# An engine-level gate on the Pool queue ahead of the edge-row gathers in the edge block

A Trainium2 kernel in raw Bass, reviewed for correctness before it was run.

## The reference

~~~python
import numpy as np
import jax
import jax.numpy as jnp
def _softmax(x, axis=-1):
    return jax.nn.softmax(x, axis=axis)
def _gelu(x):
    return jax.nn.gelu(x, approximate=True)
def _silu(x):
    return jax.nn.silu(x)
def _sigmoid(x):
    return jax.nn.sigmoid(x)
def _layernorm(x, axis=-1, eps=1e-05):
    m = jnp.mean(x, axis=axis, keepdims=True)
    v = jnp.var(x, axis=axis, keepdims=True)
    return (x - m) / jnp.sqrt(v + eps)
def _scatter_add(tgt, idx, src, axis=0):
    return tgt.at[idx].add(src)
def _segment_sum(src, seg, n):
    return jax.ops.segment_sum(src, seg, n)
kernel_name = 'mk_gnn_resnorm_d1_gnn_r8_23a17b'
def setup_inputs(seed: int=0):
    np.random.seed(seed)
    _w = jnp.asarray
    def _rec_inputs():
        import jax
        import jax.numpy as jnp
        _gk = jax.random.key(seed)
        x = -0.000202 + 1 * jax.random.normal(jax.random.fold_in(_gk, 1), (12500, 160), jnp.float32)
        src = jax.random.randint(jax.random.fold_in(_gk, 2), (400000,), 0, 12500, jnp.int32)
        dst = jax.random.randint(jax.random.fold_in(_gk, 3), (400000,), 0, 12500, jnp.int32)
        _o = jnp.argsort(dst, stable=True)
        src = src[_o]
        dst = dst[_o]
        edge_attr_4 = 0.0012443 + 1.0001 * jax.random.normal(jax.random.fold_in(_gk, 12), (400000, 4), jnp.float32)
        edge_attr_64 = 0.000127647 + 1.00004 * jax.random.normal(jax.random.fold_in(_gk, 13), (400000, 64), jnp.float32)
        node_vec1 = jax.random.uniform(jax.random.fold_in(_gk, 14), (12500, 1), jnp.float32, 0.0, 1)
        return (x, src, dst, edge_attr_4, edge_attr_64, node_vec1)
    x, src, dst, edge_attr_4, edge_attr_64, node_vec1 = _rec_inputs()
    def _L0_gnn_setup():
        import jax, jax.numpy as jnp
        import numpy as np
        N, E = (5000, 80000)
        S_IN, V_IN = (64, 32)
        S_MID, V_MID = (96, 128)
        S_OUT, V_OUT = (96, 32)
        R = 64
        FC_HID = 64
        W_NUMEL = 64 + 64 + 32 + 32 + 32
        NUM_NEIGHBORS = 16.0
        def _inv(d):
            return 1.0 / jnp.sqrt(jnp.float32(d))
        def _forward(node_features, node_attr, edge_attr, edge_scalars, lin1_ws, lin1_wv, fc_w1, fc_w2, sc_ws, sc_wv, lin2_ws, lin2_wv, edge_src, edge_dst):
            n = node_features.shape[0]
            s = node_features[:, :S_IN]
            v = node_features[:, S_IN:].reshape(n, V_IN, 3)
            a = node_attr
            sc_s = s @ sc_ws * a * _inv(S_IN)
            sc_v = jnp.einsum('nci,cd->ndi', v, sc_wv) * a[:, :, None] * _inv(V_IN)
            h_s = s @ lin1_ws * a * _inv(S_IN)
            h_v = jnp.einsum('nci,cd->ndi', v, lin1_wv) * a[:, :, None] * _inv(V_IN)
            hid = jax.nn.silu(edge_scalars @ fc_w1 * _inv(R))
            w = hid @ fc_w2 * _inv(FC_HID)
            w1, w2, w3, w4, w5 = jnp.split(w, [64, 128, 160, 192], axis=-1)
            es = h_s[edge_src]
            ev = h_v[edge_src]
            e0 = edge_attr[:, :1]
            e1 = edge_attr[:, 1:4]
            m_s1 = w1 * es * e0
            m_s2 = w4 * jnp.einsum('eci,ei->ec', ev, e1) * _inv(3)
            m_v1 = (w2 * es)[:, :, None] * e1[:, None, :]
            m_v2 = w3[:, :, None] * ev * e0[:, :, None]
            m_v3 = w5[:, :, None] * jnp.cross(ev, e1[:, None, :]) * _inv(2)
            mid_s = jnp.concatenate([m_s1, m_s2], axis=-1)
            mid_v = jnp.concatenate([m_v1, m_v2, m_v3], axis=1)
            inv_nn = 1.0 / jnp.sqrt(jnp.float32(NUM_NEIGHBORS))
            agg_s = jax.ops.segment_sum(mid_s, edge_dst, num_segments=n) * inv_nn
            agg_v = jax.ops.segment_sum(mid_v, edge_dst, num_segments=n) * inv_nn
            o_s = agg_s @ lin2_ws * a * _inv(S_MID)
            o_v = jnp.einsum('nci,cd->ndi', agg_v, lin2_wv) * a[:, :, None] * _inv(V_MID)
            pre_s = sc_s + o_s
            pre_v = sc_v + o_v
            scalars = jax.nn.silu(pre_s[:, :64])
            gates = jax.nn.sigmoid(pre_s[:, 64:96])
            gated = gates[:, :, None] * pre_v
            return jnp.concatenate([scalars, gated.reshape(n, 3 * V_OUT)], axis=-1)
        key = jax.random.key(seed)
        ks = jax.random.split(key, 13)
        return {'node_features': jax.random.normal(ks[0], (N, S_IN + 3 * V_IN), jnp.float32), 'node_attr': jnp.ones((N, 1), jnp.float32), 'edge_src': jax.random.randint(ks[1], (E,), 0, N), 'edge_dst': jax.random.randint(ks[2], (E,), 0, N), 'edge_attr': jax.random.normal(ks[3], (E, 4), jnp.float32), 'edge_scalars': jax.random.normal(ks[4], (E, R), jnp.float32), 'lin1_ws': jax.random.normal(ks[5], (S_IN, S_IN), jnp.float32), 'lin1_wv': jax.random.normal(ks[6], (V_IN, V_IN), jnp.float32), 'fc_w1': jax.random.normal(ks[7], (R, FC_HID), jnp.float32), 'fc_w2': jax.random.normal(ks[8], (FC_HID, W_NUMEL), jnp.float32), 'sc_ws': jax.random.normal(ks[9], (S_IN, S_OUT), jnp.float32), 'sc_wv': jax.random.normal(ks[10], (V_IN, V_OUT), jnp.float32), 'lin2_ws': jax.random.normal(ks[11], (S_MID, S_OUT), jnp.float32), 'lin2_wv': jax.random.normal(ks[12], (V_MID, V_OUT), jnp.float32)}
    _L0_gnn_all = _L0_gnn_setup()
    _L0_gnn_in = {k: v for k, v in _L0_gnn_all.items() if k in ('lin1_ws', 'lin1_wv', 'fc_w1', 'fc_w2', 'sc_ws', 'sc_wv', 'lin2_ws', 'lin2_wv')}
    del _L0_gnn_all
    return {'x': x, 'src': src, 'dst': dst, 'edge_attr_4': edge_attr_4, 'edge_attr_64': edge_attr_64, 'node_vec1': node_vec1, 'L0_gnn_lin1_ws': _L0_gnn_in['lin1_ws'], 'L0_gnn_lin1_wv': _L0_gnn_in['lin1_wv'], 'L0_gnn_fc_w1': _L0_gnn_in['fc_w1'], 'L0_gnn_fc_w2': _L0_gnn_in['fc_w2'], 'L0_gnn_sc_ws': _L0_gnn_in['sc_ws'], 'L0_gnn_sc_wv': _L0_gnn_in['sc_wv'], 'L0_gnn_lin2_ws': _L0_gnn_in['lin2_ws'], 'L0_gnn_lin2_wv': _L0_gnn_in['lin2_wv']}
def reference(x, src, dst, edge_attr_4, edge_attr_64, node_vec1, L0_gnn_lin1_ws, L0_gnn_lin1_wv, L0_gnn_fc_w1, L0_gnn_fc_w2, L0_gnn_sc_ws, L0_gnn_sc_wv, L0_gnn_lin2_ws, L0_gnn_lin2_wv):
    import jax
    import jax.numpy as jnp
    def _L0_gnn_ref(node_features, node_attr, edge_src, edge_dst, edge_attr, edge_scalars, lin1_ws, lin1_wv, fc_w1, fc_w2, sc_ws, sc_wv, lin2_ws, lin2_wv):
        import jax, jax.numpy as jnp
        import numpy as np
        N, E = (5000, 80000)
        S_IN, V_IN = (64, 32)
        S_MID, V_MID = (96, 128)
        S_OUT, V_OUT = (96, 32)
        R = 64
        FC_HID = 64
        W_NUMEL = 64 + 64 + 32 + 32 + 32
        NUM_NEIGHBORS = 16.0
        def _inv(d):
            return 1.0 / jnp.sqrt(jnp.float32(d))
        def _forward(node_features, node_attr, edge_attr, edge_scalars, lin1_ws, lin1_wv, fc_w1, fc_w2, sc_ws, sc_wv, lin2_ws, lin2_wv, edge_src, edge_dst):
            n = node_features.shape[0]
            s = node_features[:, :S_IN]
            v = node_features[:, S_IN:].reshape(n, V_IN, 3)
            a = node_attr
            sc_s = s @ sc_ws * a * _inv(S_IN)
            sc_v = jnp.einsum('nci,cd->ndi', v, sc_wv) * a[:, :, None] * _inv(V_IN)
            h_s = s @ lin1_ws * a * _inv(S_IN)
            h_v = jnp.einsum('nci,cd->ndi', v, lin1_wv) * a[:, :, None] * _inv(V_IN)
            hid = jax.nn.silu(edge_scalars @ fc_w1 * _inv(R))
            w = hid @ fc_w2 * _inv(FC_HID)
            w1, w2, w3, w4, w5 = jnp.split(w, [64, 128, 160, 192], axis=-1)
            es = h_s[edge_src]
            ev = h_v[edge_src]
            e0 = edge_attr[:, :1]
            e1 = edge_attr[:, 1:4]
            m_s1 = w1 * es * e0
            m_s2 = w4 * jnp.einsum('eci,ei->ec', ev, e1) * _inv(3)
            m_v1 = (w2 * es)[:, :, None] * e1[:, None, :]
            m_v2 = w3[:, :, None] * ev * e0[:, :, None]
            m_v3 = w5[:, :, None] * jnp.cross(ev, e1[:, None, :]) * _inv(2)
            mid_s = jnp.concatenate([m_s1, m_s2], axis=-1)
            mid_v = jnp.concatenate([m_v1, m_v2, m_v3], axis=1)
            inv_nn = 1.0 / jnp.sqrt(jnp.float32(NUM_NEIGHBORS))
            agg_s = jax.ops.segment_sum(mid_s, edge_dst, num_segments=n) * inv_nn
            agg_v = jax.ops.segment_sum(mid_v, edge_dst, num_segments=n) * inv_nn
            o_s = agg_s @ lin2_ws * a * _inv(S_MID)
            o_v = jnp.einsum('nci,cd->ndi', agg_v, lin2_wv) * a[:, :, None] * _inv(V_MID)
            pre_s = sc_s + o_s
            pre_v = sc_v + o_v
            scalars = jax.nn.silu(pre_s[:, :64])
            gates = jax.nn.sigmoid(pre_s[:, 64:96])
            gated = gates[:, :, None] * pre_v
            return jnp.concatenate([scalars, gated.reshape(n, 3 * V_OUT)], axis=-1)
        return _forward(node_features, node_attr, edge_attr, edge_scalars, lin1_ws, lin1_wv, fc_w1, fc_w2, sc_ws, sc_wv, lin2_ws, lin2_wv, edge_src, edge_dst)
    x = _layernorm(x + _L0_gnn_ref(x, node_vec1, src, dst, edge_attr_4, edge_attr_64, L0_gnn_lin1_ws, L0_gnn_lin1_wv, L0_gnn_fc_w1, L0_gnn_fc_w2, L0_gnn_sc_ws, L0_gnn_sc_wv, L0_gnn_lin2_ws, L0_gnn_lin2_wv), axis=-1)
    return x
_drawn_inputs = setup_inputs
def setup_inputs(seed=0):
    import zlib
    import numpy as np
    out = dict(_drawn_inputs(seed))
    spreads = {}
    factors = {}
    for name, (base, spread) in spreads.items():
        noise = np.random.default_rng([zlib.crc32(name.encode()), seed]).standard_normal(out[name].shape)
        drawn = base * np.exp(spread * noise) if base else spread * noise
        out[name] = jnp.asarray(drawn.astype(out[name].dtype))
    for name, factor in factors.items():
        out[name] = (out[name] * factor).astype(out[name].dtype)
    return out
~~~

## The kernel before

This version passed the check below.

Parts that the change does not touch are left out, as marked.

~~~python
from contextlib import ExitStack
import numpy as np
import concourse.bass as bass
from concourse import mybir
F32 = mybir.dt.float32
I32 = mybir.dt.int32
ALU = mybir.AluOpType
ACT = mybir.ActivationFunctionType
AX = mybir.AxisListType
ds = bass.ds
P = 128
N, E = 12500, 400000
S, V, HID = 64, 32, 64
F = S + 3 * V
SO = S + V
WN = 2 * S + 3 * V
PW = 14 * V
K4 = 4
AW = F
TW = AW - P
EPS = 1e-5
TILES = 3128
EP = TILES * P
QT = 4
QUADS = TILES // QT
W = 32
W8 = 8
CHECKS = 9
RING = 8
ROUNDS = QUADS // RING
REST = QUADS - ROUNDS * RING
GROUP = 2
PRING = 4
QE = QT * P
CH = QE // 2
E4_ROUNDS = 4
SRC_FIRST = 128
# ... lines 38 to 41 left out
NBLK = (N + P - 1) // P
REAL = -(-E // P)
LAST_REAL = REAL - (QUADS - 1) * QT
EARLY_QUAD = QUADS - 2
SPARE_FREE = QUADS - REST + 2
assert 0 < LAST_REAL <= QT and REST == 6 and ROUNDS == NBLK - 1
LASTN = N - (NBLK - 1) * P
CB = 4
AGG_ROWS = 99 * P
SPARE = N + W
W_ORDER = [(64, 64), (192, 32), (160, 32), (128, 32), (0, 64)]
B5X, B4Z, B2A, B5Y, B2B, B4X, B5Z, B4Y, B3X, B1A = 0, 1, 2, 3, 4, 5, 6, 8, 9, 12
PICK = [(B3X, 1), (B2A, 1), (B5X, 2), (B5X, 1)]
LOW_AT = V * PICK[1][0]
LOW_STEP = V * (PICK[0][0] - PICK[1][0])
HIGH = V * (PICK[2][0] + 5 * PICK[2][1] - 1)
assert LOW_STEP >= AW and HIGH >= V * (PICK[3][0] + 5 * PICK[3][1])
CHUNKS = K4 * F // P
CHUNKED = NBLK // CB * CB
C_W = HID ** -0.5 * 16.0 ** -0.5
C_S = C_W * SO ** -0.5
C_V = C_W * P ** -0.5
# ... lines 64 to 94 left out
def setup_block(nc, io, m):
    with ExitStack() as ctx:
        def sb(name, shape, dt=F32):
            return ctx.enter_context(nc.sbuf_tensor(name, shape, dt))
        def sem(name):
            return ctx.enter_context(nc.semaphore(name))
        SLOTS = 8
# ... lines 102 to 133 left out
        psh = [ctx.enter_context(nc.psum_tensor(f"psh{i}", [P, 2, 512], F32)) for i in range(2)]
        psp = ctx.enter_context(nc.psum_tensor("psp", [P, 512], F32))
        psf = ctx.enter_context(nc.psum_tensor("psf", [P, 512], F32))
# ... lines 137 to 176 left out
        def _(sp):
# ... lines 178 to 202 left out
            sp.wait_ge(m.es_loaded, 16)
        @block.gpsimd
        def _(pool):
            nc.gpsimd.iota(iot[:], pattern=[[1, P]], base=0, channel_multiplier=-1).then_inc(s_iota, 1)
            nc.gpsimd.iota(iotp[:, 0, :], pattern=[[0, P // W8], [1, W8]], base=0, channel_multiplier=0).then_inc(s_iota, 1)
            nc.gpsimd.iota(iotp[:, 1, :], pattern=[[0, K4], [1, K4], [0, W8]], base=0, channel_multiplier=0).then_inc(s_iota, 1)
            nc.gpsimd.iota(iotk[:], pattern=[[1, K4]], base=0, channel_multiplier=0).then_inc(s_iota, 1)
            nc.gpsimd.iota(iotw[:], pattern=[[1, W]], base=0, channel_multiplier=0).then_inc(s_iota, 1)
            nc.gpsimd.iota(iotr[:], pattern=[[P, ROUNDS - 1]], base=P, channel_multiplier=0).then_inc(s_iota, 1)
            nc.gpsimd.iota(m.spare[:], pattern=[[1, 1]], base=SPARE, channel_multiplier=1).then_inc(s_iota, 1)
            for dst, src in loads:
                pool.dma_start(dst, src).then_inc(s_w, 16)
# ... lines 215 to 265 left out
            for n, (part, to, scale) in enumerate(lin2_rows()):
                r, chunk = slice(V * (n % 4), V * (n % 4) + V), m.w5[:, n // 4, :]
                if to is None:
                    last = nc.vector.tensor_scalar(chunk[r, 0:SO], l2s[r, part, :], scale, None, ALU.mult)
                else:
                    last = nc.vector.tensor_scalar(axis(chunk[:, SO:2 * SO], r, to), l2v[r, part, :], scale, None, ALU.mult)
            then(last)
            dve.wait_ge(s_dst, 32)
            nc.vector.tensor_copy(m.base[:], m.dst[0:1, 0:TILES:QT])
            nc.vector.tensor_tensor(m.local[:], m.dst[:], tbase[:], ALU.subtract)
            for j in range(QT):
                r = slice(W * j, W * j + W)
                nc.vector.tensor_tensor(m.off[r, :, 0], tbase[r, j:TILES:QT], tbase[r, 0:TILES:QT], ALU.subtract)
                nc.vector.tensor_tensor(m.off[r, 1:QUADS, 1], tbase[r, j:TILES - QT:QT], tbase[r, QT:TILES:QT], ALU.subtract)
            nc.vector.memset(m.off[:, 0:1, 1], -1e6)
            nc.vector.tensor_tensor(delta[:], tbase[:, QT:TILES:QT], tbase[:, 0:TILES - QT:QT], ALU.subtract)
            nc.vector.tensor_tensor(fence[:], tbase[:, (2 * RING + 1) * QT:TILES:RING * QT], iotr[:], ALU.subtract)
            then(nc.vector.tensor_tensor(
                after[:].rearrange("p (q t) -> p q t", t=QT), m.dst[:, 0:TILES - QT].rearrange("p (q t) -> p q t", t=QT),
                tbase[:, QT:TILES:QT].unsqueeze(2).to_broadcast([P, QUADS - 1, QT]), ALU.subtract))
            nc.vector.tensor_reduce(ext[:, 0:1], m.local[:], AX.X, ALU.max)
            nc.vector.tensor_reduce(ext[:, 1:2], m.local[:], AX.X, ALU.min)
            nc.vector.tensor_reduce(ext[:, 2:3], m.off[:, :, 0], AX.X, ALU.max)
            nc.vector.tensor_reduce(ext[:, 3:4], m.off[:, :, 0], AX.X, ALU.min)
            nc.vector.tensor_reduce(ext[:, 4:5], delta[:], AX.X, ALU.max)
            nc.vector.tensor_reduce(ext[:, 5:6], delta[:], AX.X, ALU.min)
            nc.vector.tensor_reduce(ext[:, 7:8], fence[:], AX.X, ALU.min)
            then(nc.vector.tensor_reduce(ext[:, 6:7], after[:], AX.X, ALU.max))
            def check(n, value, limit, op):
                return nc.vector.tensor_scalar(bad[:, n:n + 1], value, float(limit), None, op)
            check(0, ext[:, 0:1], W8 - 1, ALU.is_gt)
            check(1, ext[:, 1:2], 0, ALU.is_lt)
            check(2, ext[:, 2:3], W - W8, ALU.is_gt)
            check(3, ext[:, 3:4], 0, ALU.is_lt)
            check(4, ext[:, 4:5], W, ALU.is_gt)
            check(5, ext[:, 5:6], 1, ALU.is_lt)
            check(6, ext[:, 6:7], 0, ALU.is_gt)
            check(8, ext[:, 7:8], 0, ALU.is_lt)
            nc.vector.tensor_copy(place[:, 0:1], tbase[:, 0:1])
            nc.vector.tensor_copy(place[:, 2:3], tbase[:, EARLY_QUAD * QT:EARLY_QUAD * QT + 1])
            then(nc.vector.tensor_copy(place[:, 1:2], tbase[:, TILES - QT:TILES - QT + 1]))
            nc.vector.tensor_scalar(place[:, 0:1], place[:, 0:1], 0.0, None, ALU.is_gt)
            nc.vector.tensor_scalar(place[:, 2:3], place[:, 2:3], float((NBLK - 1) * P), None, ALU.is_lt)
            then(nc.vector.tensor_scalar(place[:, 1:2], place[:, 1:2], float(N - W), None, ALU.is_lt))
            nc.vector.tensor_reduce(bad[:, 7:8], place[:], AX.X, ALU.max).then_inc(s_bad, 1)
            dve.wait_ge(s_badn, 1)
            then(nc.vector.tensor_reduce(badn[:], psf[0:1, 0:CHECKS], AX.X, ALU.add))
            then(nc.vector.tensor_copy(m.misses[:], badn[:]))
        @block.tensor
        def _(pe):
            pe.wait_ge(s_ones, 1)
            def keep_warm(columns):
                nc.tensor.matmul(psf[:, 0:columns], ones[:], wide[:, 0:columns], start=True, stop=True)
            for n in range(6):
                keep_warm(512)
            pe.wait_ge(s_lw, 1)
            def out_of(c, b):
                return psh[c % 2][:, b // 2, F * (b % 2):F * (b % 2) + F]
            def chunk(c, i, widths, arrived, free):
                keep_warm(256)
                pe.wait_ge(s_xin[c], arrived)
                for v in range(len(widths) // 2):
                    if free:
                        pe.wait_ge(s_hcp, CB * (SLOTS * i + c - 2) + 2 * v + 2)
                    for b in (2 * v, 2 * v + 1):
                        nc.tensor.matmul(out_of(c, b)[0:widths[b], 0:P], xa[:, c, b * P:b * P + widths[b]], lw1[:], start=True,
                                         stop=True)
                    r = slice(S * v, S * v + S)
                    both = psh[c % 2][:, v, 0:2 * F].rearrange("p (b f) -> p b f", f=F)[:, :, P:F]
                    nc.tensor.matmul(both, xz[r, c, :], lw1z[r, :], start=True, stop=True).then_inc(s_hps, 2)
            for c in range(SLOTS):
                chunk(c, 0, [P] * CB, 32, c >= 2)
                if c == 0:
                    pe.wait_ge(s_row, 1)
                    for n in range(2):
                        ins = nc.tensor.matmul(psp[:, n:n + 1], rowp[:, n, :], ones[0:1, 0:1], start=True, stop=True)
                    ins.then_inc(s_place, 1)
            with pe.Fori(1, rounds) as i:
                for c in range(SLOTS):
                    chunk(c, i, [P] * CB, 32 * (i + 1), True)
            chunk(0, rounds, [P, LASTN], 32 * rounds + 32, True)
            pe.wait_ge(s_bad, 1)
            nc.tensor.matmul(psf[0:1, 0:CHECKS], ones[:, 0:1], bad[:], start=True, stop=True).then_inc(s_badn, 1)
        @block.scalar
        def _(act):
            act.dma_start(m.es[:], io["esP"][:, 0:2 * CH]).then_inc(m.es_loaded, 16)
            act.wait_ge(s_ones, 1)
            nc.scalar.activation(warm[:], ones[:, 0:1], ACT.Silu)
            act.wait_ge(s_a, 32)
            def chunk(c, i, first):
                if not first:
                    act.wait_ge(s_hout[c], 16 * i)
                at = SLOTS * i + c
                for b in range(CB):
                    if b % 2 == 0:
                        act.wait_ge(s_hps, CB * at + b + 2)
                        act.sem_inc(s_tick, 1)
                    nc.scalar.activation(hrow[:, c, b, :], psh[c % 2][:, b // 2, F * (b % 2):F * (b % 2) + F], ACT.Copy,
                                         scale=a_rows[:, ds(at * CB + b, 1)]).then_inc(s_hcp, 1)
                act.wait_ge(s_hcp, CB * (at + 1))
                act.dma_start(m.h[ds(at * (CB * P), CB * P), :].rearrange("(p b) f -> p b f", b=CB),
                              hrow[:, c, :, :]).then_inc(s_hout[c], 16)
            for c in range(SLOTS):
                chunk(c, 0, True)
            with act.Fori(1, rounds) as i:
                for c in range(SLOTS):
                    chunk(c, i, False)
            act.wait_ge(s_hout[0], 16 * rounds)
            done = CB * chunks
            for b, width in enumerate([P, LASTN]):
                act.wait_ge(s_hps, done + 2)
                nc.scalar.activation(hrow[0:width, 0, b, :], psh[0][0:width, 0, F * b:F * b + F], ACT.Copy,
                                     scale=m.a[0:width, done + b:done + b + 1]).then_inc(s_hcp, 1)
            act.wait_ge(s_hcp, done + 2)
            act.dma_start(m.h[done * P:done * P + P, :], hrow[:, 0, 0, :]).then_inc(s_hout[0], 16)
            act.dma_start(m.h[done * P + P:N, :], hrow[0:LASTN, 0, 1, :]).then_inc(s_hout[0], 16)
def edge_block(nc, io, m):
    with ExitStack() as ctx:
        def sb(name, shape, dt=F32):
            return ctx.enter_context(nc.sbuf_tensor(name, shape, dt))
        def sem(name):
            return ctx.enter_context(nc.semaphore(name))
        es, es_loaded = m.es, m.es_loaded
        hid = sb("hid", [P, 2 * CH])
        idx = sb("idx", [P, 1], I32)
        rows = sb("rows", [P, RING * QT, F])
        prod = sb("prod", [P, PRING, QT, PW])
        sel = sb("sel", [P, PRING, QT, K4, W8])
        tsum = sb("tsum", [P, 2, 512])
        shifts = sb("shifts", [P, PRING, 2, K4, W])
        aggsb = sb("aggsb", [P, 2, AW])
        ag = sb("nag", [P, K4 * AW])
        xin = sb("nxin", [P, F + 2 * P])
        turned = sb("turned", [P, CHUNKS, P])
        act_s = sb("act_s", [P, S])
        tanh_g = sb("tanh_g", [P, V])
        vec_s = sb("vec_s", [P, 3 * V])
        yn = sb("yn", [P, F])
        stats = sb("stats", [P, 6])
        aggr = sb("aggr", [P, 2])
        rstd = sb("rstd", [P, 1])
        dstrow = sb("dstrow", [P, P], I32)
        same = sb("same", [P, P])
        before = sb("before", [P, P])
        nbefore = sb("nbefore", [P, 2])
        rowf = sb("rowf", [P, 2])
        row = sb("row", [P, 1], I32)
        gsel = sb("gsel", [P, K4, P])
        gsum = sb("gsum", [P, K4 * AW])
        psw = [ctx.enter_context(nc.psum_tensor(f"psw{b}", [P, QT, 256], F32)) for b in range(2)]
        psx = ctx.enter_context(nc.psum_tensor("psx", [P, 2 * CH], F32))
        pst = ctx.enter_context(nc.psum_tensor("pst_e", [P, 512], F32))
        psd = ctx.enter_context(nc.psum_tensor("psd", [P, 512], F32))
        psg = ctx.enter_context(nc.psum_tensor("psg", [P, 512], F32))
        win = psd[:, 0:W8]
        shift = psd[:, W8:W8 + P]
        hot = psd[:, W8 + P:W8 + 2 * P].rearrange("p (b t w) -> p b t w", b=2, w=W8)
        y, gate = psd[:, W8 + 2 * P:W8 + 2 * P + F], psd[:, W8 + 2 * P + F:W8 + 2 * P + F + V]
        kept = sem("constants_kept")
        e4_loaded = sem("e4_loaded")
        src_loaded = sem("src_loaded")
        hid_summed = sem("hid_summed")
        hid_ready = sem("hid_ready")
        w_ready = sem("w_ready")
        loads_seen = sem("loads_seen")
        stores_seen = sem("stores_seen")
        rows_loaded = [sem(f"rows_loaded{u}") for u in range(RING)]
        pad_cleared = sem("pad_cleared")
        hot_ready = sem("hot_ready")
        prod_ready = sem("prod_ready")
        shifts_ready = sem("shifts_ready")
        tiles_summed = sem("tiles_summed")
        tsum_copied = sem("tsum_copied")
        quad_summed = sem("quad_summed")
        agg_copied = sem("agg_copied")
        agg_stored = [sem(f"agg_stored{b}") for b in range(2)]
        n_in = [sem(f"n_in{c}") for c in range(3)]
        n_turned = sem("n_turned")
        n_freed = sem("n_freed")
        n_lin = sem("n_lin")
        n_gate = sem("n_gate")
        n_mul = sem("n_mul")
        n_res = sem("n_res")
        n_stats = sem("n_stats")
        n_aggr = sem("n_aggr")
        n_var = sem("n_var")
        n_std = sem("n_std")
        n_rstd = sem("n_rstd")
        n_norm = sem("n_norm")
        n_out = sem("n_out")
        n_tick = sem("n_tick")
        g_zero = sem("g_zero")
        g_cleared = sem("g_cleared")
        g_es = sem("g_es")
        g_dst = sem("g_dst")
        g_hid = sem("g_hid")
        g_act = sem("g_act")
        g_w = sem("g_w")
        g_idx = sem("g_idx")
        g_seen = sem("g_seen")
        g_rows = sem("g_rows")
        g_prod = sem("g_prod")
        g_step = sem("g_step")
        g_row = sem("g_row")
        g_sum = sem("g_sum")
        g_copy = sem("g_copy")
        g_added = sem("g_added")
        block = ctx.enter_context(nc.Block())
        def weigh(out, w, vec, blocks, frm, axes, n):
            out = out[:, :, V * blocks[0]:V * blocks[0] + 3 * V * len(blocks)] if len(blocks) > 1 and blocks[1] - blocks[0] == 3 \
                else out[:, :, V * blocks[0]:V * blocks[0] + V * len(blocks)]
            if len(blocks) > 1 and blocks[1] - blocks[0] == 3:
                out = out.rearrange("p t (i s c) -> p t i s c", s=3, c=V)[:, :, :, 0, :]
            else:
                out = out.rearrange("p t (i c) -> p t i c", c=V)
            w_part = w[:, :, frm:frm + V].unsqueeze(2).to_broadcast([P, n, len(blocks), V])
            ev = vec[:, :, S + V * axes.start:S + V * axes.stop].rearrange("p t (i c) -> p t i c", c=V)
            return nc.vector.tensor_tensor(out, w_part, ev, ALU.mult)
        def all_products(out, w, vec, n):
            weigh(out, w, vec, (B5X, B5Y, B5Z), S, range(0, 3), n)
            weigh(out, w, vec, (B4X, B4Y), S + V, range(0, 2), n)
            weigh(out, w, vec, (B4Z,), S + V, range(2, 3), n)
            weigh(out, w, vec, (B3X, B3X + 1, B3X + 2), S + 2 * V, range(0, 3), n)
            w2 = out[:, :, V * B2A:V * B2A + 2 * S].rearrange("p t (b s c) -> p t b s c", s=2, c=V)[:, :, :, 0, :]
            halves = "p t (b c) -> p t b c"
            nc.vector.tensor_tensor(w2, w[:, :, 0:S].rearrange(halves, c=V), vec[:, :, 0:S].rearrange(halves, c=V), ALU.mult)
            return nc.vector.tensor_tensor(out[:, :, V * B1A:V * B1A + S], w[:, :, S + 3 * V:WN], vec[:, :, 0:S], ALU.mult)
        def work_bufs(o, y, yn, small, small2):
            o.y, o.yn = y, yn
            o.act_s, o.vec_s = small[:, 0:S], small[:, S:S + 3 * V]
            o.tanh_g, o.gate, o.stats, o.aggr, o.rstd = (
                small2[:, x:z] for x, z in ((0, V), (V, 2 * V), (2 * V, 2 * V + 6), (2 * V + 6, 2 * V + 8), (2 * V + 8, 2 * V + 9)))
            return o
        def input_bufs(o, sums, inputs, turned_sums):
            o.ag, o.xin, o.turned = sums, inputs, turned_sums
            o.xr, o.xs, o.xv = inputs[:, 0:F], inputs[0:S, F:F + P], inputs[0:3 * V, F + P:F + 2 * P]
            return o
        def psum_bufs(o, four, last, lin):
            o.four, o.last, o.lin = four, last, lin
            return o
        main = psum_bufs(input_bufs(Shared(), ag[:], xin[:], turned[:]), psx[:], psx[:, 0:P], psx[:, 0:2 * SO])
        main.y, main.yn, main.act_s, main.vec_s = y, yn[:], act_s[:], vec_s[:]
        main.tanh_g, main.gate, main.stats, main.aggr, main.rstd = tanh_g[:], gate, stats[:], aggr[:], rstd[:]
        late = psum_bufs(input_bufs(Shared(), ag[:], xin[:], turned[:]), psx[:], psx[:, 0:P], psx[:, 0:2 * SO])
        work_bufs(late, gsum[:, 0:F], gsum[:, F:2 * F], gsum[:, 2 * F:3 * F], gsum[:, 3 * F:4 * F])
        def spare_bufs(v):
            def slots(x, z):
                return rows[:, 16 * v + x:16 * v + z, :].rearrange("p k f -> p (k f)")
            at, work = 16 * v + (8 if v else 4), 16 * v + (4 if v else 7)
            o = input_bufs(Shared(), slots(0, K4), slots(at - 16 * v, at - 16 * v + 3)[:, 0:F + 2 * P],
                           slots(11, 15).rearrange("p (c n) -> p c n", n=P))
            work_bufs(o, rows[:, work, :], rows[:, work + 1, :], rows[:, work + 2, :], rows[:, work + 3, :])
            bank = psw[v][:].rearrange("p t w -> p (t w)")
            return psum_bufs(o, bank[:, 0:512], bank[:, 512:512 + P], bank[:, 512 + P:512 + P + 2 * SO])
        spare = [spare_bufs(v) for v in range(2)]
        @block.sync
        def _(sp):
            miss = sp.value_load(m.misses[0:1, 0:1], min_val=0, max_val=CHECKS * P)
            def node_sums(k, width, bufs, c):
                nodes, r = ds(k * P, width), slice(0, width)
                sp.dma_start(bufs.ag[r, :], m.agg[nodes, :]).then_inc(n_in[c], 16)
            def node_inputs(k, width, bufs, c):
                nodes, r = ds(k * P, width), slice(0, width)
                sp.dma_start(bufs.xin, io["xN"][ds(k * P, P), :]).then_inc(n_in[c], 16)
            def node_load(k, width, bufs, c, free):
                if free:
                    sp.wait_ge(n_res, k)
                sp.sem_inc(loads_seen, 1)
                node_sums(k, width, bufs, c)
                node_inputs(k, width, bufs, c)
            def node_store(k, width, bufs):
                sp.wait_ge(n_norm, k + 1)
                sp.sem_inc(loads_seen, 1)
                sp.dma_start(io["out"][ds(k * P, width), :], bufs.yn[0:width, :]).then_inc(n_out, 16)
            def round_of(R, quads, loading, storing):
                if loading:
                    sp.wait_ge(agg_stored[0], 16 * ((RING // 2) * R + 1))
                    sp.sem_inc(loads_seen, 1)
                    node_load(R - 2, P, main, 0, storing)
                if quads < RING:
                    sp.wait_ge(prod_ready, SPARE_FREE)
                    sp.sem_inc(loads_seen, 1)
                    node_inputs(NBLK - 2, P, spare[0], 1)
                    node_inputs(NBLK - 1, LASTN, spare[1], 2)
                    sp.wait_ge(agg_stored[1], 16 * (EARLY_QUAD // 2))
                    sp.sem_inc(loads_seen, 1)
                    node_sums(NBLK - 2, P, spare[0], 1)
                if storing and quads == RING:
                    node_store(R - 3, P, main)
            def load_sources():
                sp.dma_start(m.src[:, SRC_FIRST:TILES], io["srcT"][:, SRC_FIRST:TILES]).then_inc(src_loaded, 16)
            with sp.If(miss == 0):
                load_sources()
                round_of(2, RING, True, False)
                with sp.Fori(3, ROUNDS) as R:
                    round_of(R, RING, True, True)
                round_of(ROUNDS, REST, True, True)
                for b in range(2):
                    sp.wait_ge(agg_stored[b], 16 * (QUADS // 2))
                sp.sem_inc(loads_seen, 1)
                node_sums(NBLK - 1, LASTN, spare[1], 2)
                node_store(ROUNDS - 3, P, main)
                node_store(ROUNDS - 2, P, late)
                node_store(NBLK - 2, P, spare[0])
                node_store(NBLK - 1, LASTN, spare[1])
                sp.wait_ge(n_out, 16 * NBLK)
            with sp.Else():
                load_sources()
                sp.wait_ge(g_zero, 1)
                with sp.Fori(0, AGG_ROWS // P) as b:
                    sp.dma_start(m.agg[ds(b * P, P), :], gsum[:]).then_inc(g_cleared, 16)
                sp.wait_ge(g_cleared, 16 * (AGG_ROWS // P))
                def tile(q, u, first):
                    if not first:
                        sp.wait_ge(g_added, 16 * (QT * q + u))
                        sp.sem_inc(loads_seen, 1)
                    h = S * (u % 2)
                    sp.dma_start(es[0:S, 0:P], io["esP"][h:h + S, ds(q * CH + P * (u // 2), P)]).then_inc(g_es, 16)
                    sp.dma_start(dstrow[:], io["dst"][ds(QT * q + u, 1), :].to_broadcast([P, P])).then_inc(g_dst, 16)
                for u in range(QT):
                    tile(0, u, u == 0)
                with sp.Fori(1, QUADS) as q:
                    for u in range(QT):
                        tile(q, u, False)
                sp.wait_ge(g_added, 16 * TILES)
                node_load(0, P, main, 0, False)
                with sp.Fori(1, NBLK - 1) as k:
                    node_store(k - 1, P, main)
                    node_load(k, P, main, 0, True)
                node_store(NBLK - 2, P, main)
                node_load(NBLK - 1, LASTN, main, 0, True)
                node_store(NBLK - 1, LASTN, main)
                sp.wait_ge(n_out, 16 * NBLK)
        @block.gpsimd
        def _(pool):
            miss = pool.value_load(m.misses[0:1, 0:1], min_val=0, max_val=CHECKS * P)
            def gather(q, j, summed):
                u = q % RING
                if summed:
                    pool.wait_ge(tiles_summed, summed)
                t = q * QT + j
                if t == SRC_FIRST:
                    pool.wait_ge(src_loaded, 16)
                nc.gpsimd.indirect_dma_start(
                    out=rows[:, u * QT + j, :], out_offset=None, in_=m.h,
                    in_offset=bass.IndirectOffsetOnAxis(ap=m.src[:, t:t + 1], axis=0)).then_inc(rows_loaded[u], 16)
            with pool.If(miss == 0):
                for q in range(QUADS):
                    for j in range(QT if q < QUADS - 1 else LAST_REAL):
                        gather(q, j, max(0, q - 2) if j == 0 and q % GROUP == 0 and q >= GROUP else 0)
            with pool.Else():
                with pool.Fori(0, TILES) as t:
                    pool.wait_ge(g_idx, t + 1)
                    pool.sem_inc(g_seen, 1)
                    nc.gpsimd.indirect_dma_start(
                        out=rows[:, 0, :], out_offset=None, in_=m.h,
                        in_offset=bass.IndirectOffsetOnAxis(ap=idx[:, 0:1], axis=0)).then_inc(g_rows, 16)
                    pool.wait_ge(g_copy, t + 1)
                    pool.sem_inc(g_seen, 1)
                    nc.gpsimd.indirect_dma_start(
                        out=m.agg, out_offset=bass.IndirectOffsetOnAxis(ap=row[:, 0:1], axis=0),
                        in_=gsum[:], in_offset=None, compute_op=ALU.add).then_inc(g_added, 16)
        @block.scalar
        def _(act):
            miss = act.value_load(m.misses[0:1, 0:1], min_val=0, max_val=CHECKS * P)
            def load(r):
                act.dma_start(es[:], io["esP"][:, ds(r * (2 * CH), 2 * CH)]).then_inc(es_loaded, 16)
            def load_edges(q):
                tiles = slice(E4_FIRST + q * E4_PIECE, E4_FIRST + (q + 1) * E4_PIECE)
                act.dma_start(m.e4[:, tiles, :], io["e4T"][:, tiles, :]).then_inc(e4_loaded, 16)
            def activate(r, free, following):
                act.wait_ge(hid_summed, r + 1)
                if free:
                    act.wait_ge(w_ready, 2 * r)
                nc.scalar.activation(hid[:], psx[:], ACT.Silu, scale=HID ** -0.5).then_inc(hid_ready, 1)
                if following:
                    load(r + 1)
            def copy_out(q, i, b, free):
                act.wait_ge(quad_summed, q + 1)
                if free:
                    act.wait_ge(agg_stored[b], 16 * i)
                for k in range(K4):
                    r = slice(W * k, W * k + W)
                    ins = nc.scalar.activation(aggsb[r, b, :], joined(psg[r, :], k), ACT.Copy)
                ins.then_inc(agg_copied, 1)
            bases = [act.alloc_register(f"base{u}") for u in range(RING)]
            def load_bases(R, quads):
                act.load(bases[0:quads], m.base[0:1, ds(R * RING, quads)])
            def store(q, i, b, u, free):
                at = act.snap(bases[u], min_val=0, max_val=N - 1)
                act.wait_ge(agg_copied, q + 1)
                act.sem_inc(stores_seen, 1)
                if b:
                    act.wait_ge(agg_stored[0], 16 * (i + 1))
                elif free:
                    act.wait_ge(agg_stored[1], 16 * i)
                act.sem_inc(stores_seen, 1)
                act.dma_start(m.agg[ds(at, W), :].rearrange("n (k c) -> k n c", k=K4),
                              aggsb[:, b, :]).then_inc(agg_stored[b], 16)
            def copy_tiles(q, b):
                act.wait_ge(tiles_summed, q + 1)
                nc.scalar.activation(tsum[:, b, 0:PW], pst[:, 0:PW], ACT.Copy).then_inc(tsum_copied, 1)
            def node_copy(k, width, bufs):
                act.wait_ge(n_turned, 2 * k + 1)
                src = bufs.four.rearrange("p (c n) -> p c n", c=4)[:, :, 0:width]
                nc.scalar.activation(bufs.turned[:, 0:4, 0:width], src, ACT.Copy).then_inc(n_freed, 1)
            def node_copy_last(k, width, bufs):
                act.wait_ge(n_turned, 2 * k + 2)
                nc.scalar.activation(bufs.turned[:, 4, 0:width], bufs.last[:, 0:width], ACT.Copy).then_inc(n_freed, 1)
            def node_gates(k, width, bufs):
                r, col = slice(0, width), ds(k, 1)
                act.wait_ge(n_lin, k + 1)
                act.sem_inc(n_tick, 1)
                nc.scalar.activation(bufs.act_s[r, :], bufs.lin[r, 0:S], ACT.Silu, scale=m.a[r, col])
                nc.scalar.activation(bufs.tanh_g[r, :], bufs.lin[r, S:SO], ACT.Tanh, scale=m.ahalf[r, col])
                nc.scalar.activation(bufs.vec_s[r, :], bufs.lin[r, SO:2 * SO], ACT.Copy, scale=m.a[r, col]).then_inc(n_freed, 1)
            def node_std(k, width, bufs):
                act.wait_ge(n_var, k + 1)
                nc.scalar.activation(bufs.rstd[0:width, :], bufs.rstd[0:width, :], ACT.Sqrt).then_inc(n_std, 1)
            def round_of(R, quads, first, turning, gating, edges=False):
                rest = quads < RING
                for u in range(quads):
                    i, b = R * (RING // 2) + u // 2, u % 2
                    if b == 0 and not (rest and u == quads - 2):
                        activate(i + 1, True, not (rest and u == quads - 4))
                    if gating and u == 1:
                        node_gates(R - 3, P, main)
                    if turning and u == (3 if rest else 5):
                        node_copy(R - 2, P, main)
                    if turning and u == (4 if rest else 7):
                        node_copy_last(R - 2, P, main)
                    if u or not first:
                        copy_out(R * RING + u - 1, i - 1 + b, 1 - b, not first or u >= 3)
                    copy_tiles(R * RING + u, b)
                    if u or not first:
                        store(R * RING + u - 1, i - 1 + b, 1 - b, (u - 1) % RING, not first or u >= 3)
                    if rest and u == 5:
                        node_gates(R - 2, P, late)
                    if u == 0:
                        load_bases(R, quads)
                    if edges:
                        load_edges(u)
                    if gating and u == 6:
                        node_std(R - 3, P, main)
            with act.If(miss == 0):
                activate(0, False, True)
                round_of(0, RING, True, False, False)
                round_of(1, RING, False, False, False, True)
                round_of(2, RING, False, True, False)
                for R in range(3, ROUNDS):
                    round_of(R, RING, False, True, True)
                round_of(ROUNDS, REST, False, True, True)
                copy_out(QUADS - 1, QUADS // 2 - 1, 1, True)
                store(QUADS - 1, QUADS // 2 - 1, 1, REST - 1, True)
                node_copy(NBLK - 2, P, spare[0])
                node_copy_last(NBLK - 2, P, spare[0])
                node_gates(NBLK - 2, P, spare[0])
                node_copy(NBLK - 1, LASTN, spare[1])
                node_copy_last(NBLK - 1, LASTN, spare[1])
                node_gates(NBLK - 1, LASTN, spare[1])
                node_std(ROUNDS - 3, P, main)
                node_std(ROUNDS - 2, P, late)
                node_std(NBLK - 2, P, spare[0])
                node_std(NBLK - 1, LASTN, spare[1])
            with act.Else():
                for q in range(E4_PIECES):
# ... lines 732 to 749 left out
        def _(dve):
# ... lines 751 to 858 left out
            with dve.Else():
# ... lines 860 to 862 left out
                STEPS = 6
# ... lines 864 to 1010 left out
def build(nc, io):
    with ExitStack() as ctx:
        def sb(name, shape, dt=F32):
            return ctx.enter_context(nc.sbuf_tensor(name, shape, dt))
        m = Shared()
        m.h = nc.dram_tensor("h_table", (N, F), F32).ap()
        m.agg = nc.dram_tensor("agg_table", (AGG_ROWS, K4 * AW), F32).ap()
# ... lines 1018 to 1037 left out
        m.es_loaded = ctx.enter_context(nc.semaphore("es_loaded"))
        setup_block(nc, io, m)
        edge_block(nc, io, m)
def kernel(x, src, dst, edge_attr_4, edge_attr_64, node_vec1, L0_gnn_lin1_ws, L0_gnn_lin1_wv, L0_gnn_fc_w1,
# ... lines 1042 to 1075 left out
    for name, a in arrays.items():
        a = np.ascontiguousarray(a)
        launch[f"in_{name}"] = a
        io[name] = nc.dram_tensor(f"in_{name}", a.shape, mybir.dt.from_np(a.dtype), kind="ExternalInput").ap()
    io["out"] = nc.dram_tensor("out", (N, F), F32, kind="ExternalOutput").ap()
# ... lines 1081 to 1083 left out
~~~

## The change

The fast path of the edge block gathers source rows into an eight-quad ring, throttled on the Pool queue by how many quads the tensor engine has summed. This version adds a one-element SBUF cell and has GpSimd clear it right after each throttle wait. The wait is then followed by a cheap Pool instruction, and the group of indirect DMAs comes behind that. Gather targets, semaphore totals and the arithmetic stay as they were.

~~~diff
--- before.py
+++ after.py
@@ -387,8 +387,9 @@
             return ctx.enter_context(nc.semaphore(name))
         es, es_loaded = m.es, m.es_loaded
         hid = sb("hid", [P, 2 * CH])
         idx = sb("idx", [P, 1], I32)
+        gate_cell = sb("gate_cell", [1, 1])
         rows = sb("rows", [P, RING * QT, F])
         prod = sb("prod", [P, PRING, QT, PW])
         sel = sb("sel", [P, PRING, QT, K4, W8])
         tsum = sb("tsum", [P, 2, 512])
@@ -602,8 +603,9 @@
             def gather(q, j, summed):
                 u = q % RING
                 if summed:
                     pool.wait_ge(tiles_summed, summed)
+                    nc.gpsimd.memset(gate_cell[:], 0.0)
                 t = q * QT + j
                 if t == SRC_FIRST:
                     pool.wait_ge(src_loaded, 16)
                 nc.gpsimd.indirect_dma_start(
~~~

## The check

The check is the build for the chip, then a run in the instruction-level simulator with its race detector on. The run must end, and the outputs must be finite and agree with the reference within bounds. The ways it can end:

A. it passes
B. a data race: two accesses to the same memory (SBUF, PSUM or DRAM) that nothing orders, a PSUM bank conflict among them
C. a semaphore race: a wait that different increments can meet, or an increment or clear that is not ordered with a wait and can change what the wait sees
D. deadlock or hang: instructions wait on each other for ever, whether the build finds the cycle, the simulator stops, or the run times out
E. NaN or inf turns up in an output or on the way
F. wrong values: finite, but they differ from the reference by more than the check allows
G. a read of memory that was never written or still holds another tile's data, or an access out of bounds
H. the build refuses the kernel: no space, an operand or instruction that the hardware rules do not allow, or a check of the builder such as low-precision accumulation
I. the chip stops the program with an error

## The review, before the run

**What changes.** `gate_cell = sb("gate_cell", [1, 1])` is allocated between `idx` and `rows`. `nc.gpsimd.memset(gate_cell[:], 0.0)` follows `pool.wait_ge(tiles_summed, summed)`. Nothing reads the cell.

**Trips.** QUADS is 3128 / 4 = 782. `summed` is nonzero only for j = 0, q even and q - 2 > 0, so q = 4, 6, ..., 780. That gives 389 memsets, with waits from 2 to 778. The memset increments nothing, so every count on `tiles_summed` and `rows_loaded[u]` is unchanged. It waits on nothing new, so no cycle can form. The slow path in `pool.Else()` does not call `gather`.

**Does the wait still hold back the DMA?** This is the first real suspicion. If the wait rode on the memset alone and the DMA were issued independently, gathers could overwrite `rows` while earlier products still read them.
- The passing version already has this shape on the scalar queue. In `activate(0, False, True)`, `act.wait_ge(hid_summed, r + 1)` is followed by an activation and then by `load(r + 1)`. That DMA overwrites `es` with no wait of its own.
- The DMA is safe against the tensor engine's reads of `es` only if a wait orders everything behind it on its queue. The check accepted that.
- On Pool, descriptors are built by the Q7 cores, so the gather stays behind the memset in the same stream.

**Ring reuse.** Quad 8 reuses quad 0's slot after `tiles_summed >= 6`. Quad 9 has no wait of its own, but 6 covers quad 1. This margin is as before.

**Memset against memset.** This place deserves the least trust. Consecutive clears write the same four bytes with no semaphore between them.
- The gathers in between do not prove that a clear finished. The setup block's `act.wait_ge(s_hcp, CB * (at + 1))` before its store shows that a DMA issue does not imply completion of earlier engine work.
- Only program order on Pool separates the two writes. A detector that demands a semaphore for every same-engine overlap would report a race here.
- The Trainium skill's "GPSIMD Engine Reference" places the Pool hazard where an instruction reads partitions that a different core wrote. Here both writes are on partition 0, so one core performs them in order, and there is no read.
- The passing code relies on in-order completion within an engine: `then(...)` on the last of several vector writes covers the earlier ones. It also repeats unsynchronised writes on the tensor engine in `keep_warm` into `psf`. That is weaker evidence, because PE is a different engine.
- Both writes store the same 0.0, so no value can go wrong. Only the detector's strictness matters.

**Cell against other owners.** The cell may lie over a setup-block tensor that has been released. The two blocks are separate, and all edge-block tensors already depend on that boundary. The first clear also comes after two quads have been summed. No other instruction names the cell.

**Space and alignment.** The visible edge tensors come to about 78 KB per partition. The persistent tables add roughly 100 KB: `e4` is about 50 KB, and `src`, `dst` and `local` are about 12.5 KB each. Four more bytes, or a padded slot, should fit in the roughly 208 KiB that the skill's "SBUF — State Buffer" page gives as usable. The hidden allocations leave a little doubt. Later tensors shift by at least one fp32 element and remain 4-byte aligned.

**Operand rules.** A Pool memset of an fp32 [1, 1] SBUF cell touches no PSUM and is an ordinary Pool operation.

**Uninitialised reads and numerics.** The cell is write-only. No product, selection, sum or normalisation changes. NaN, wrong values and out-of-bounds access have no new route.

**Semaphores.** No new semaphore, clear or shared increment appears. `tiles_summed` keeps its producer and its thresholds.

Chances: A 69%, B 23%, C 1%, D 2%, E 0.5%, F 1%, G 0.5%, H 2.5%, I 0.5%.

Forecast: A

## The result

The version failed with a data race.

~~~text
RaceCondition: Single-core race (core 0)
WRITE(gate_cell) without proper synchronization with prior op WRITE(gate_cell) which is Pool instruction #53, but this WRITE is only synchronized with Pool instructions through #36.
Prior Instruction I-1435 :  PL Memset wait:S[tiles_summed]>=2 out=[dt.float32@gate_cell_set:[[1, 1], [1, 1]]] mode=Const constant=0 
Current Instruction I-1461 :  PL Memset wait:S[tiles_summed]>=4 out=[dt.float32@gate_cell_set:[[1, 1], [1, 1]]] mode=Const constant=0 
~~~

## The repair

A later version passed the same check. Against the failing version:

~~~diff
--- before.py
+++ after.py
@@ -382,19 +382,19 @@
 def edge_block(nc, io, m):
     with ExitStack() as ctx:
         def sb(name, shape, dt=F32):
             return ctx.enter_context(nc.sbuf_tensor(name, shape, dt))
         def sem(name):
             return ctx.enter_context(nc.semaphore(name))
         es, es_loaded = m.es, m.es_loaded
         hid = sb("hid", [P, 2 * CH])
         idx = sb("idx", [P, 1], I32)
-        gate_cell = sb("gate_cell", [1, 1])
+        gate_cells = sb("gate_cells", [1, QUADS // GROUP])
         rows = sb("rows", [P, RING * QT, F])
         prod = sb("prod", [P, PRING, QT, PW])
         sel = sb("sel", [P, PRING, QT, K4, W8])
         tsum = sb("tsum", [P, 2, 512])
         shifts = sb("shifts", [P, PRING, 2, K4, W])
         aggsb = sb("aggsb", [P, 2, AW])
         ag = sb("nag", [P, K4 * AW])
         xin = sb("nxin", [P, F + 2 * P])
         turned = sb("turned", [P, CHUNKS, P])
@@ -598,19 +598,19 @@
                 node_store(NBLK - 1, LASTN, main)
                 sp.wait_ge(n_out, 16 * NBLK)
         @block.gpsimd
         def _(pool):
             miss = pool.value_load(m.misses[0:1, 0:1], min_val=0, max_val=CHECKS * P)
             def gather(q, j, summed):
                 u = q % RING
                 if summed:
                     pool.wait_ge(tiles_summed, summed)
-                    nc.gpsimd.memset(gate_cell[:], 0.0)
+                    nc.gpsimd.memset(gate_cells[:, q // GROUP:q // GROUP + 1], 0.0)
                 t = q * QT + j
                 if t == SRC_FIRST:
                     pool.wait_ge(src_loaded, 16)
                 nc.gpsimd.indirect_dma_start(
                     out=rows[:, u * QT + j, :], out_offset=None, in_=m.h,
                     in_offset=bass.IndirectOffsetOnAxis(ap=m.src[:, t:t + 1], axis=0)).then_inc(rows_loaded[u], 16)
             with pool.If(miss == 0):
                 for q in range(QUADS):
                     for j in range(QT if q < QUADS - 1 else LAST_REAL):
~~~

## Why

**The fault.** Two lines make it. `gate_cell = sb("gate_cell", [1, 1])` allocates a single element. `nc.gpsimd.memset(gate_cell[:], 0.0)` writes that same element each time the throttle branch in `gather` is taken. The memset carries no `.then_inc`, and the increments on the gathers come from their DMA transfers, so no increment on this path signals that the memset has completed.

**Which trips collide.** The branch runs when `summed` is nonzero, with `summed = max(0, q - 2)` at j = 0 and q even. At q = 2 it is 0, so the first memset is at q = 4 and waits for `tiles_summed` >= 2. The second is at q = 6 and waits for >= 4. These are the two values in the message, so the checker stopped at the first pair. The branch is taken 389 times (q = 4, 6, ..., 780), and each memset after the first repeats the write of the one before it.

**Why the wait does not order them.** `tiles_summed` >= 4 says that quads 0 to 3 have been summed. Their 16 gathers (4 quads of `QT` = 4) all stand in the Pool stream before the memset at q = 4. The producers behind that count can therefore all finish without that memset having completed. The wait proves progress on work older than the first memset and says nothing about the memset.

The tool puts this in numbers: the earlier write is Pool instruction #53, and the later one is synchronised only through #36. The message does not list the Pool instructions between the two numbers, so it does not itself say what #36 is.

The message also shows that the checker gives no credit for Pool program order between these two writes. Both writes sit on one in-order queue, and it still asks for a semaphore path from the completion of one to the start of the other.

**The repair.** `gate_cells = sb("gate_cells", [1, QUADS // GROUP])` allocates 782 / 2 = 391 elements. `nc.gpsimd.memset(gate_cells[:, q // GROUP:q // GROUP + 1], 0.0)` writes column q / 2, so columns 2 to 390 are each written once. Columns 0 and 1 are neither written nor read. No two memsets share a byte, so the pair in the message no longer exists.

Both changed lines are needed, and the repair has no others. This removes the hazard rather than hiding it: with one writer per cell and no reader, there is nothing to order between the memsets. The cost is 391 × 4 = 1564 bytes per partition.

Another form would keep one cell, put a `.then_inc` on the memset, and have Pool wait on that semaphore before the next one (not run). It would add a wait to each group.

**Not settled.** The runs do not show whether the memset changes the timing of the gathers. The version before the change passed without it, so the check does not need it. The runs also do not show why the checker accepts the six opening `keep_warm` matmuls into `psf`, which have no wait between them.

## On a chip

Nothing shown suggests harm on a chip. Both instructions store the same 0.0 and no instruction reads the cell. By the Trainium skill's "GPSIMD Engine Reference" one Q7 core serves a given partition in every Pool instruction, and the stale-read hazard described there needs a reader on another core, so here only the checker objects.

## The review in hindsight

The review found the exact place. Under "Memset against memset" it said the clears write the same four bytes with no semaphore between them, and that a strict detector "would report a race here". It gave B 23% and still forecast A.

The step that went wrong was: "The passing code relies on in-order completion within an engine: `then(...)` on the last of several vector writes covers the earlier ones." That shows only that an increment on a later instruction covers earlier ones for somebody who waits on it. It does not show that a later overlapping write may go without a wait. The remark that both writes store 0.0 was right about values and, as the review said, left only the detector's strictness to decide; the message names the two accesses and reports them although both have constant=0.

The printed code held better evidence. In the setup block the vector engine copies into `place`, closes the group with `then(...)`, and only afterwards rewrites `place` on the same engine. That rewrite also reads `place`, so it shows care over same-engine order but does not isolate write against write. The scalar engine waits on its own `s_hcp` before its store. The review itself noted that the memset "increments nothing". Following that one step further, no wait between one clear and the next establishes that the earlier one completed.

It was right to call `keep_warm` weaker evidence because it runs on another engine.

## What to carry to other kernels

When an added instruction writes a scratch cell on every trip, treat the cell as a reused buffer even if nobody reads it. Find the completion signal of one write and the wait that carries it to the next. If neither the instruction nor a later compute instruction on its engine has a `.then_inc` that is waited on (an increment on a later DMA does not count), look for what else could order the writes; on Pool this checker did not accept program order in its place. Count what a nearby wait really proves: here, of the work on Pool, it covered only what was issued before the earlier write. For this write-only cell, a separate element per trip removed the conflict without a new semaphore.
